# A change to a kernel

A Trainium2 kernel in raw Bass. Each change is traced through the code before it is run; then its result is given, and at the end why.

## The inputs

From the reference program:

~~~python
kernel_name = 'mk_flamingo_gated_d2_seqx_r4_a4b20e'
~~~

The reference program's inputs, by name, type and shape:

~~~text
x: float32 [16, 256, 256]
ctx_1024: float32 [16, 256, 256]
itok_BxSx2_0_63: int32 [16, 256, 2]
mask_Bx1xSxS2_ik1: int32 [16, 1, 256, 256]
g_xattn: float32 [2]
g_ffn: float32 [2]
L0_xattn_Wq: float32 [256, 256]
L0_xattn_bq: float32 [256]
L0_xattn_Wk: float32 [256, 256]
L0_xattn_bk: float32 [256]
L0_xattn_Wv: float32 [256, 256]
L0_xattn_bv: float32 [256]
L0_xattn_Wp: float32 [256, 256]
L0_xattn_bp: float32 [256]
L0_ffn_gate_w: float32 [8, 256]
L0_ffn_gate_bias: float32 [8]
L0_ffn_w1: float32 [8, 512, 256]
L0_ffn_w2: float32 [8, 256, 512]
L0_ffn_w3: float32 [8, 512, 256]
L0_ffn_sw1: float32 [512, 256]
L0_ffn_sw2: float32 [256, 512]
L0_ffn_sw3: float32 [512, 256]
L1_xattn_W_q: float32 [256, 1024]
L1_xattn_b_q: float32 [1024]
L1_xattn_W_k: float32 [256, 1024]
L1_xattn_b_k: float32 [1024]
L1_xattn_W_v: float32 [256, 1024]
L1_xattn_b_v: float32 [1024]
L1_xattn_W_o: float32 [1024, 256]
L1_xattn_b_o: float32 [256]
L1_ffn_clip_x: float32 [1]
L1_ffn_clip_down: float32 [1]
L1_ffn_w_gate: float32 [704, 256]
L1_ffn_w_up: float32 [704, 256]
L1_ffn_w_down: float32 [256, 704]
~~~

## The kernel

This version passes the check below. Parts that the changes do not touch are left out, as marked.

~~~python
import concourse.bass as bass
from concourse import mybir
from contextlib import ExitStack
import math
import numpy as np
F32 = mybir.dt.float32
F16 = mybir.dt.float16
BF16 = mybir.dt.bfloat16
I32 = mybir.dt.int32
U32 = mybir.dt.uint32
ACT = mybir.ActivationFunctionType
ALU = mybir.AluOpType
AX = mybir.AxisListType
B, S, D = 16, 256, 256
P = 128
TILES = B * S // P
KD = D // P
# ... lines 18 to 21 left out
    def __init__(self, sem, per, start=1):
        self.sem, self.per, self.start = sem, per, start
    def wait(self, eng, b, k):
        eng.wait_ge(self.sem, b * self.per + k + self.start)
class Chain:
    def __init__(self, sem, per):
        self.sem, self.per = sem, per
    def begin(self, b):
        self.b, self.k = b, 0
    def link(self, eng, ins):
        self.k += 1
        ins.then_inc(self.sem, 1)
        eng.wait_ge(self.sem, self.b * self.per + self.k)
    def end(self):
        assert self.k == self.per, (self.k, self.per)
class Scope:
    taken = []
    def __init__(self, nc, ctx, tag):
        self.nc, self.ctx, self.tag = nc, ctx, tag
    def sb(self, name, shape, dt=F32):
        return self.ctx.enter_context(self.nc.sbuf_tensor(f"{self.tag}_{name}", shape, dt))
    def ps(self, name, shape, dt=F32):
        return self.ctx.enter_context(self.nc.psum_tensor(f"{self.tag}_{name}", shape, dt))
    def sem(self, name):
        sem = self.nc.alloc_semaphore(f"{self.tag}_{name}")
        Scope.taken.append(sem)
        return sem
    def counter(self, name, per, start=1):
        sig = Counter(self.sem(name), per, start)
        if start:
            self.nc.sync.sem_inc(sig.sem, start)
        return sig
# ... lines 54 to 59 left out
def three_products(nc, out, a_hi, a_lo, b_hi, b_lo, chunks):
    n = 0
    last = None
    for kt in range(chunks):
        for a, b in ((a_hi, b_hi), (a_hi, b_lo), (a_lo, b_hi)):
            last = nc.tensor.matmul(out, a(kt), b(kt), start=(n == 0), stop=(n == 3 * chunks - 1))
            n += 1
    return last
# ... lines 68 to 116 left out
            def link(ins):
                ch.link(dve, ins)
# ... lines 119 to 153 left out
def layernorm_stats(nc, ctx, tag, X, st, mean, rstd, whole=False):
# ... lines 155 to 171 left out
            def link(ins):
                ch.link(dve, ins)
# ... lines 174 to 191 left out
def load_split(nc, ctx, tag, jobs, width, beside=None):
    s = Scope(nc, ctx, tag)
    NS = min(len(jobs), 4)
    stage = [s.sb(f"stage{i}", [P, width]) for i in range(NS)]
    loaded = [s.sem(f"loaded{i}") for i in range(NS)]
    hi_ready, lo_ready = s.sem("hi_ready"), s.sem("lo_ready")
# ... lines 198 to 243 left out
def attention0(nc, ctx, X, st, mean, rstd, ctxT_d, w_d, bias_d, consts):
# ... lines 245 to 251 left out
    W = {n: (s.sb(f"w{n}h", [P, KD * D], F16), s.sb(f"w{n}l", [P, KD * D], F16)) for n in "qkvp"}
# ... lines 253 to 335 left out
    with nc.Block() as block:
        @block.sync
        def _(sp):
            for i, n in enumerate("qkvp"):
                sp.dma_start(bias[:, i, :], bias_d[n].partition_broadcast(2)).then_inc(consts_in, 16)
            src = ctxT_d.rearrange("(k p) t -> p k t", p=P)
# ... lines 342 to 360 left out
        def _(pool):
# ... lines 362 to 375 left out
            def work(b, par):
# ... lines 377 to 379 left out
                def link(ins):
                    rope_steps.link(pool, ins)
                def rope(raw, stack, high, low, full, done):
# ... lines 383 to 396 left out
                    rows = stack[:].rearrange("p t h r -> p (t h) r")
# ... lines 398 to 411 left out
                def dots(which, stack, row, dot, done):
                    def go():
# ... lines 414 to 417 left out
                        rows, d = stack[:].rearrange("p t h r -> p (t h) r"), cr[:, which, :, :].rearrange("p t h -> p (t h)")
# ... lines 419 to 427 left out
        def _(pe):
            pe.wait_ge(cleared, CLEARED)
            pe.wait_ge(bias_steps, 4)
            def with_bias(out, which, a_hi, a_lo, j):
                n = "qkvp"[which]
                ts = slice(j * P, (j + 1) * P)
# ... lines 434 to 629 left out
        def _(dve):
# ... lines 631 to 641 left out
            def work(b, par):
# ... lines 643 to 690 left out
                def low():
                    o_hi.wait(dve, b, 1)
                    nc.vector.tensor_tensor(ol[:].rearrange("p k t -> p (k t)"), pG[:], oh[:].rearrange("p k t -> p (k t)"),
                                            ALU.subtract).then_inc(o_lo.sem, 1)
# ... lines 695 to 710 left out
def attention1(nc, ctx, X, XW, st, ctxT_d, mask_d, bias_d, consts, POS, GW, y_d):
# ... lines 712 to 747 left out
    rstd = [s.sb(f"rstd{i}", [P, 2]) for i in range(2)]
# ... lines 749 to 808 left out
    with nc.Block() as block:
        @block.sync
        def _(sp):
# ... lines 812 to 815 left out
            src = ctxT_d.rearrange("(k p) t -> p k t", p=P)
# ... lines 817 to 841 left out
        def _(pool):
# ... lines 843 to 863 left out
            def front(b, par):
                def context_low():
                    ctx_hi.wait(pool, b, 1)
                    nc.gpsimd.tensor_tensor(cl[par][:], ctxin[:], ch[par][:], ALU.subtract).then_inc(ctx_lo.sem, 1)
                def split(q):
# ... lines 869 to 874 left out
                    nc.gpsimd.tensor_tensor(KN[1][:, pr, :], k32[q % 2][:], KN[0][:, pr, :], ALU.subtract).then_inc(k_split.sem, 1)
# ... lines 876 to 892 left out
        def _(pe):
# ... lines 894 to 902 left out
            def front(b, par):
# ... lines 904 to 935 left out
                def values(n, kt):
# ... lines 937 to 942 left out
                    ts, cs = slice(j * P, (j + 1) * P), slice(half * 512, half * 512 + 512)
# ... lines 944 to 951 left out
            def back(b, par):
# ... lines 953 to 988 left out
                def project(p2):
# ... lines 990 to 992 left out
                    for j in range(2):
                        ts = slice(j * P, (j + 1) * P)
# ... lines 995 to 1005 left out
        def _(act):
            act.wait_ge(consts_in, 64)
            nc.scalar.activation(bvh[:], bvt[:], ACT.Copy).then_inc(folds, 1)
            nc.scalar.activation(bqk[:, 0, :], bqk[:, 0, :], ACT.Copy, scale=float(dh) ** -0.5).then_inc(folds, 1)
            act.wait_ge(folds, 2)
            def front(b, par):
                def context_high():
# ... lines 1013 to 1015 left out
                    nc.scalar.activation(ch[par][:], ctxin[:], ACT.Copy).then_inc(ctx_hi.sem, 1)
                def inputs():
                    f_full.wait(act, b, 1)
                    nc.scalar.activation(xh[:].rearrange("p k t -> p (k t)"), pF[par][:], ACT.Copy).then_inc(x_hi.sem, 1)
# ... lines 1020 to 1026 left out
                def values(n):
# ... lines 1028 to 1031 left out
                    nc.scalar.activation(VH[par][:, j, half * 512:half * 512 + 512], pF[(9 + n + par) % 2][:], ACT.Copy).then_inc(v_hi.sem, 1)
                return plan((0, context_high), (START, inputs), *[(QUERIES[2 * q + 1], lambda q=q: queries(q)) for q in range(4)],
                            *[(VALUES[2 * q + 1], lambda q=q: values(q)) for q in range(4)])
            def back(b, par):
# ... lines 1036 to 1042 left out
                def high(u):
# ... lines 1044 to 1047 left out
                    nc.scalar.activation(PH[p2 % 2][:, :, :, j * P:(j + 1) * P].rearrange("p a k q -> p (a k) q"),
                                         pT[u % 2][:].rearrange("p a k q -> p (a k) q"), ACT.Copy).then_inc(p_hi.sem, 1)
                def out_high(p2):
                    pv_full.wait(act, b, p2 + 1)
                    nc.scalar.activation(oh[p2 % 2][:], pO[:], ACT.Copy, scale=1.0 / LIFT).then_inc(o_hi.sem, 1)
# ... lines 1053 to 1057 left out
        def _(dve):
            dve.wait_ge(consts_in, 64)
            dve.wait_ge(folds, 2)
            nc.vector.tensor_tensor(bvl[:], bvt[:], bvh[:], ALU.subtract).then_inc(folded, 1)
# ... lines 1062 to 1064 left out
            def comb(b, par, turn):
                def link(ins):
                    comb_steps.link(dve, ins)
                def add(q):
# ... lines 1069 to 1075 left out
                    nc.vector.scalar_tensor_tensor(x, routed[par][q][:], GW[:, k, bass.ds(2 * b + j, 1)], x, ALU.mult, ALU.add).then_inc(combined.sem, 1)
# ... lines 1077 to 1096 left out
            def front(b, par):
# ... lines 1098 to 1105 left out
                def inputs():
                    x_hi.wait(dve, b, 1)
                    nc.vector.tensor_tensor(xl[:].rearrange("p k t -> p (k t)"), pF[par][:], xh[:].rearrange("p k t -> p (k t)"),
                                            ALU.subtract).then_inc(x_lo.sem, 1)
# ... lines 1110 to 1116 left out
                def queries(q):
                    q_hi.wait(dve, b, q + 1)
                    for a in range(2):
                        p2 = 2 * q + a
                        last = nc.vector.scalar_tensor_tensor(QN[1][:, p2, :], pF[(5 + q + par) % 2][:, a * S:(a + 1) * S], bqk[:, 0, p2:p2 + 1],
                                                              QN[0][:, p2, :], ALU.add, ALU.subtract)
                    last.then_inc(q_lo.sem, 1)
                def values(n):
                    j, half = n // 2, n % 2
                    cs = slice(half * 512, half * 512 + 512)
                    v_hi.wait(dve, b, n + 1)
                    nc.vector.tensor_tensor(VL[par][:, j, cs], pF[(9 + n + par) % 2][:], VH[par][:, j, cs], ALU.subtract).then_inc(v_lo.sem, 1)
# ... lines 1129 to 1131 left out
            def back(b, par):
# ... lines 1133 to 1138 left out
                def low(u):
                    p2, j = u // 2, u % 2
                    p_hi.wait(dve, b, u + 1)
                    f = "p a k q -> p (a k) q"
                    nc.vector.tensor_tensor(PL[p2 % 2][:, :, :, j * P:(j + 1) * P].rearrange(f), pT[u % 2][:].rearrange(f),
                                            PH[p2 % 2][:, :, :, j * P:(j + 1) * P].rearrange(f), ALU.subtract).then_inc(p_lo.sem, 1)
                def out_low(p2):
                    o_hi.wait(dve, b, p2 + 1)
                    nc.vector.scalar_tensor_tensor(ol[p2 % 2][:], pO[:], 1.0 / LIFT, oh[p2 % 2][:], ALU.mult, ALU.subtract).then_inc(o_lo.sem, 1)
# ... lines 1148 to 1159 left out
                        last = tile_stats(nc, X, st, 2 * b + j)
                    last.then_inc(measured.sem, 1)
                return {}, plan(*[(u, lambda u=u: maxima(u)) for u in range(UNITS)], *[(u + LAG_R, lambda u=u: inverse(u)) for u in range(UNITS)],
                            *[(u + LAG_T, lambda u=u: low(u)) for u in range(UNITS)],
                            *[(2 * p2 + LAG_PV, lambda p2=p2: out_low(p2)) for p2 in range(PAIRS)], (END, finish), (END + 1, statistics))
            batches(dve, comb, front, back)
            measured.wait(dve, B, 0)
# ... lines 1167 to 1175 stand in the diff
    stage = [s.sb(f"stage{i}", [P, KD * F0]) for i in range(NS)]
# ... lines 1177 to 1204 stand in the diff
            dve.wait_ge(gate_hi, 1)
            nc.vector.tensor_tensor(gwl[:], gin[:], gwh[:], ALU.subtract).then_inc(gate_lo, 1)
            def low(t):
                hi_ready.wait(dve, t, 1)
                nc.vector.tensor_tensor(row[t % NR][:, 1, :], xn[t % 2][:], row[t % NR][:, 0, :], ALU.subtract).then_inc(lo_ready.sem, 1)
            def keep(t):
                xt_full.wait(dve, t, 1)
                nc.vector.tensor_copy(XT[:, :, :, t * P:(t + 1) * P], pX[t % 2][:]).then_inc(xt_ready.sem, 1)
            low(0)
            for t in range(1, TILES):
                low(t)
# ... lines 1216 to 1218 left out
        def _(act):
            act.wait_ge(gate_in, 16)
            nc.scalar.activation(gwh[:], gin[:], ACT.Copy).then_inc(gate_hi, 1)
            def normalise(t):
                if t > 1:
                    lo_ready.wait(act, t, -1)
                nc.scalar.activation(xn[t % 2][:], X[:, t, :], ACT.Identity, bias=nb[:, t:t + 1], scale=rstd[:, t:t + 1]).then_inc(xn_ready.sem, 1)
            def high(t):
                xn_ready.wait(act, t, 1)
                if t >= NR:
# ... lines 1229 to 1259 stand in the diff
            def transposes(t):
                lo_ready.wait(pe, t, 1)
                if t > 1:
                    xt_ready.wait(pe, t, -1)
                for part in range(2):
                    for kt in range(KD):
                        last = nc.tensor.transpose(pX[t % 2][:, part, kt, :], row[t % NR][:, part, kt * P:(kt + 1) * P], consts[1][:])
# ... lines 1267 to 1283 stand in the diff
    BLOCKS, BT = TILES // 4, 4 * P
# ... lines 1285 to 1291 stand in the diff
    oh = [s.sb(f"oh{k}", TE) for k in range(TOPK)]
    w = s.sb("w", [P, TOPK, TILES])
    picked = s.sb("picked", TE, BF16)
    eidx = s.sb("eidx", TE)
    earlier, ones = s.sb("earlier", [P, P], BF16), s.sb("ones", [P, P], BF16)
    excl, tot = s.sb("excl", TE), s.sb("tot", TE)
    scan = (bi, cand)
    steps, more = s.sb("steps", [P, NE, TILES]), s.sb("more", [P, NE, TILES])
    tiles = s.sb("tiles", [P, NE])
    ends = [s.sb(f"ends{i}", [P, NE]) for i in range(2)]
    first = s.sb("first", [P, NE])
    posf = s.sb("posf", [P, TOPK, TILES])
    sid, tok, lane = s.sb("sid", [P, SLOT_TILES]), s.sb("tok", [P, TILES]), s.sb("lane", [P, P])
    ecmp, ef = pair[:].rearrange("p (s e) -> p s e", e=NE), s.sb("ef", [P, SLOT_TILES])
    stage = [s.sb(f"stage{q}", [P, KD * F0 // 2]) for q in range(2)]
# ... lines 1307 to 1309 left out
    eidx_i, steps_i = row_of(excl).bitcast(I32).rearrange("p (t e) -> p t e", e=NE), row_of(tot).bitcast(I32).rearrange("p (e t) -> p e t", e=NE)
    lane_i, sid_i, tok_i = whole_i[:, 0:P], whole_i[:, P:P + SLOT_TILES], whole_i[:, P + SLOT_TILES:P + SLOT_TILES + TILES]
    GROUP, MIDDLE = 4, 2048.0
    GROUPS = TOPK * TILES // GROUP
    inner, outer, rest = more[:, 0:2, :], more[:, 2:4, :], more[:, 4:6, :]
    where = [row_of(t).bitcast(F16).rearrange("p (g n) -> p g n", g=GROUP) for t in (excl, tot)]
    which = [row_of(t).bitcast(F16)[:, 0:GROUP * SLOT_TILES].rearrange("p (g n) -> p g n", g=GROUP) for t in (tmp, sc)]
    equal = row_of(steps).bitcast(F16)[:, 0:GROUP * SLOT_TILES].rearrange("p (g n) -> p g n", g=GROUP)
    pG, pU = [s.ps(f"pG{i}", [P, BT]) for i in range(2)], [s.ps(f"pU{i}", [P, BT]) for i in range(2)]
# ... lines 1319 to 1340 stand in the diff
            nc.gpsimd.iota(eidx_i, pattern=[[0, TILES], [1, NE]], base=0, channel_multiplier=0).then_inc(iotas, 1)
            nc.gpsimd.iota(tok_i, pattern=[[P, TILES]], base=0, channel_multiplier=1).then_inc(iotas, 1)
            nc.gpsimd.iota(steps_i, pattern=[[0, NE], [P, TILES]], base=0, channel_multiplier=0).then_inc(iotas, 1)
            nc.gpsimd.iota(sid_i, pattern=[[1, SLOT_TILES]], base=0, channel_multiplier=0).then_inc(iotas, 1)
            nc.gpsimd.iota(lane_i, pattern=[[1, P]], base=0, channel_multiplier=0).then_inc(iotas, 1)
            nc.gpsimd.memset(earlier[:], 0.0).then_inc(iotas, 1)
            nc.gpsimd.memset(ones[:], 1.0).then_inc(iotas, 1)
            pool.wait_ge(iotas, 7)
            nc.gpsimd.affine_select(out=earlier[:], in_=earlier[:], compare_op=ALU.is_ge, fill=1.0, base=0,
# ... lines 1350 to 1356 stand in the diff
                n, m = g // FK, g % FK
                ts, fs = slice(n * BT, (n + 1) * BT), slice(m * P, (m + 1) * P)
                for bank, W, full, free in ((pG, W1, gate_full, silu_ready), (pU, W3, up_full, h_ready)):
                    if g > 1:
                        free.wait(pe, g, -1)
                    three_products(nc, bank[g % 2][:], lambda kt: W[0][:, NE, kt, fs], lambda kt: W[1][:, NE, kt, fs],
                                   lambda kt: XT[:, 0, kt, ts], lambda kt: XT[:, 1, kt, ts], KD).then_inc(full.sem, 1)
            def down(t):
                j = t % 4
                hl_ready.wait(pe, (t // 4 + 1) * FK, 0)
                if t > 1:
                    y_out.wait(pe, t, -1)
                js = slice(j * P, (j + 1) * P)
                three_products(nc, pY[t % 2][:], lambda k: hh[:, k, js], lambda k: hl[:, k, js],
                               lambda k: W2[0][:, NE, k, :], lambda k: W2[1][:, NE, k, :], FK).then_inc(y_full.sem, 1)
# ... lines 1372 to 1377 left out
            for g in range(STEPS):
                up(g)
                if 0 < g - IDS_AT <= GROUPS:
                    identities(g - IDS_AT - 1)
                if g == COUNT_AT:
# ... lines 1383 to 1392 left out
        def _(act):
            act.wait_ge(exp_in, 1)
            nc.scalar.activation(sc[:], tmp[:], ACT.Exp).then_inc(exp_out, 1)
            def silu(g):
                gate_full.wait(act, g, 1)
                if g:
                    h_ready.wait(act, g, 0)
                nc.scalar.activation(SG[:], pG[g % 2][:], ACT.Silu).then_inc(silu_ready.sem, 1)
            def high(g):
                n, m = g // FK, g % FK
                h_ready.wait(act, g, 1)
                if n:
                    y_full.wait(act, 4 * n, 0)
                nc.scalar.activation(hh[:, m, :], h[:], ACT.Copy).then_inc(hh_ready.sem, 1)
            def weight_high(n):
                src, hi, lo = halves[n]
                act.wait_ge(staged[n % 2], 16 * (n // 2 + 1))
# ... lines 1410 to 1418 stand in the diff
            ch = Chain(route_steps, 0)
            ch.begin(0)
            def link(ins):
                ch.link(dve, ins)
            def over_e(ap):
                return ap.unsqueeze(2).broadcast_to(TE)
            def flat(t):
# ... lines 1426 to 1429 left out
            def patterns(n):
                if n > 1:
                    dve.wait_ge(hot_used, n - 1)
                link(V.tensor_tensor(equal, sid[:].unsqueeze(1).broadcast_to([P, GROUP, SLOT_TILES]),
                                     pairs(outer, n).unsqueeze(2).broadcast_to([P, GROUP, SLOT_TILES]), ALU.is_equal))
                V.tensor_tensor(where[n % 2], lane[:].unsqueeze(1).broadcast_to([P, GROUP, P]),
                                pairs(inner, n).unsqueeze(2).broadcast_to([P, GROUP, P]), ALU.is_equal)
                link(V.tensor_tensor(which[n % 2], equal, pairs(tok, n).unsqueeze(2).broadcast_to([P, GROUP, SLOT_TILES]), ALU.mult))
# ... lines 1438 to 1450 stand in the diff
                link(V.reduce_sum(sm[:], sc[:], AX.X))
                link(V.reciprocal(sm[:], sm[:]))
                link(V.tensor_tensor(sc[:], sc[:], over_e(sm[:]), ALU.mult))
                link(V.tensor_tensor(bi, sc[:], gb[:].unsqueeze(1).broadcast_to(TE), ALU.add))
            def choose(k):
                link(V.reduce_max(mx[:], bi, AX.X))
                link(V.tensor_tensor(tmp[:], bi, over_e(mx[:]), ALU.is_equal))
                link(V.scalar_tensor_tensor(flat(cand), flat(eidx), -float(NE), flat(tmp), ALU.add, ALU.mult))
                link(V.tensor_reduce(mx[:], cand, AX.X, ALU.min))
                link(V.tensor_scalar(mx[:], mx[:], float(NE), None, ALU.add))
# ... lines 1461 to 1471 left out
            def running(pair):
                src, n = (tot, 0) if pair == 0 else (scan[1], 2)
                for sh in ((1, 2), (4, 8, 16))[pair]:
                    dst = scan[n % 2]
                    V.tensor_copy(dst[:, 0:sh, :], src[:, 0:sh, :])
                    link(V.tensor_tensor(dst[:, sh:, :], src[:, sh:, :], src[:, :TILES - sh, :], ALU.add))
                    src, n = dst, n + 1
            def expert_starts():
                incl = scan[0]
                link(V.tensor_tensor(more[:], incl[:, TILES - 1, :].unsqueeze(2).broadcast_to([P, NE, TILES]), steps[:], ALU.is_gt))
                link(V.reduce_sum(tiles[:], more[:], AX.X))
                src, n = tiles, 0
                for sh in (1, 2, 4):
                    dst = ends[n % 2]
                    V.tensor_copy(dst[:, 0:sh], src[:, 0:sh])
                    link(V.tensor_tensor(dst[:, sh:], src[:, sh:], src[:, :NE - sh], ALU.add))
                    src, n = dst, n + 1
                link(V.tensor_tensor(first[:], ends[0][:], tiles[:], ALU.subtract))
                link(V.tensor_scalar(first[:], first[:], float(P), None, ALU.mult))
            def positions():
                link(V.tensor_tensor(excl[:], excl[:], scan[0][:], ALU.add))
                link(V.tensor_tensor(excl[:], excl[:], tot[:], ALU.subtract))
                link(V.tensor_tensor(excl[:], excl[:], first[:].unsqueeze(1).broadcast_to(TE), ALU.add))
# ... lines 1495 to 1501 stand in the diff
                V.scalar_tensor_tensor(inner.rearrange("p k t -> p (k t)"), outer.rearrange("p k t -> p (k t)"), -float(P),
                                       posf[:].rearrange("p k t -> p (k t)"), ALU.mult, ALU.add).then_inc(placed, 1)
                dve.wait_ge(placed, 1)
            def expert_table():
                link(V.tensor_scalar(GW[:], w[:], gates[:, 2:3], None, ALU.mult))
                link(V.tensor_tensor(ecmp, sid[:].unsqueeze(2).broadcast_to([P, SLOT_TILES, NE]),
                                     ends[0][:].unsqueeze(1).broadcast_to([P, SLOT_TILES, NE]), ALU.is_ge))
                link(V.reduce_sum(ef[:], ecmp, AX.X))
                link(V.tensor_scalar(ef[:], ef[:], float(NE - 1), None, ALU.min))
                link(V.tensor_copy(ETAB[:], ef[0:1, :]))
# ... lines 1512 to 1520 stand in the diff
                    running(0)
                elif g == COUNT_AT + 2:
# ... lines 1523 to 1531 stand in the diff
            def hidden(g):
                up_full.wait(dve, g, 1)
                silu_ready.wait(dve, g, 1)
                if g:
                    hh_ready.wait(dve, g, 0)
                    hl_ready.wait(dve, g, 0)
                V.tensor_tensor(h[:], SG[:], pU[g % 2][:], ALU.mult).then_inc(h_ready.sem, 1)
            def low(g):
                n, m = g // FK, g % FK
                hh_ready.wait(dve, g, 1)
                if n:
                    y_full.wait(dve, 4 * n, 0)
                V.tensor_tensor(hl[:, m, :], h[:], hh[:, m, :], ALU.subtract).then_inc(hl_ready.sem, 1)
            def result(t):
                y_full.wait(dve, t, 1)
                V.scalar_tensor_tensor(X[:, t, :], pY[t % 2][:], gates[:, 2:3], X[:, t, :], ALU.mult, ALU.add).then_inc(y_out.sem, 1)
# ... lines 1548 to 1558 stand in the diff
            dve.wait_ge(hot_used, GROUPS)
            V.tensor_scalar(IDS[:], pI[:], MIDDLE, None, ALU.add)
def steps_of(eng, n, step):
    step(0, 0, lambda d: d // 4, True, False)
    with eng.Fori(0, n // 4 - 1) as i:
        for u in range(1, 5):
            step(i * 4 + u, u % 4, lambda d: i + (u + d) // 4, False, False)
    for st in range(n - 3, n):
        step(st, st % 4, lambda d: (st + d) // 4, False, st == n - 1)
def mlp_phase(nc, ctx, tag, n, W1, W3, W2, consts, routed, ahead):
    ident, ident16, gates = consts[0], consts[1], consts[7]
    s = Scope(nc, ctx, tag)
    SG, h = s.sb("SG", [P, F0]), s.sb("h", [P, F0])
    hh, hl = s.sb("hh", [P, FK, P], F16), s.sb("hl", [P, FK, P], F16)
    pG, pU, pH = s.ps("pG", [P, F0]), s.ps("pU", [P, F0]), s.ps("pH", [P, FK * P])
    pY = s.ps("pY", [P, D])
    gate_full, up_full = s.counter("gate_full", 1), s.counter("up_full", 1)
    silu_ready, h_ready = s.counter("silu_ready", 1), s.counter("h_ready", 1)
    ht_full, hh_ready, hl_ready = s.counter("ht_full", 1), s.counter("hh_ready", 1), s.counter("hl_ready", 1)
    y_full, y_out = s.counter("y_full", 1), s.counter("y_out", 1)
    if routed:
        IDS, ETAB, rows_d, y_d = routed
# ... lines 1581 to 1584 left out
        pX = s.ps("pX", [P, 2, KD, P], F16)
        idx_ready = s.counter("idx_ready", 1)
        gathered = [s.counter(f"gathered{i}", 16, start=0) for i in range(4)]
        stored = [s.counter(f"stored{i}", 16) for i in range(4)]
        xt_full, xt_ready = s.counter("xt_full", 1), s.counter("xt_ready", 1)
    if ahead:
        XW, next_w_d = ahead
        stage = [s.sb(f"stage{i}", [P, KD * F0]) for i in range(2)]
        staged = [s.sem(f"staged{i}") for i in range(2)]
# ... lines 1594 to 1596 left out
        def columns(j, part):
            return XW[:, 2 * (j // 2) + part, (j % 2) * KD * F0:(j % 2 + 1) * KD * F0]
        def next_load(eng, j):
            src = next_w_d["qkvo"[j // 2]].rearrange("(k p) n -> p k n", p=P)
            k = src.shape[1] // 2
            eng.dma_start(stage[j % 2][:].rearrange("p (k n) -> p k n", k=k), src[:, (j % 2) * k:(j % 2 + 1) * k, :]).then_inc(staged[j % 2], 16)
    with nc.Block() as block:
        if routed:
            @block.gpsimd
            def _(pool):
                def next_low(j):
                    pool.wait_ge(next_hi, j + 1)
                    nc.gpsimd.tensor_tensor(columns(j, 1), stage[j % 2][:], columns(j, 0), ALU.subtract).then_inc(next_lo, 1)
                def gather(st, q):
                    nc.gpsimd.tensor_copy(idx[q][:], IDS[:, bass.ds(st, 1)]).then_inc(idx_ready.sem, 1)
                    idx_ready.wait(pool, st, 1)
                    nc.gpsimd.nop(nofuse=True)
                    nc.gpsimd.indirect_dma_start(out=xg[q][:].rearrange("p a d -> p (a d)"), out_offset=None, in_=rows_d,
# ... lines 1615 to 1626 left out
            def _(sp):
                yv = y_d.rearrange("(s p) d -> s p d", p=P)
                with sp.Fori(0, n // 4) as i:
                    for q in range(4):
                        st = i * 4 + q
                        y_out.wait(sp, st, 1)
                        sp.dma_start(yv[bass.ds(st, 1), :, :].rearrange("a p d -> (a p) d"), yb[q][:]).then_inc(stored[q].sem, 16)
                for q in range(4):
                    stored[q].wait(sp, n // 4, 0)
        @block.tensor
        def _(pe):
# ... lines 1638 to 1648 left out
            def down(st):
                e = expert(st)
                hl_ready.wait(pe, st, 1)
                y_out.wait(pe, st, 0)
                three_products(nc, pY[:], lambda k: hh[:, k, :], lambda k: hl[:, k, :],
                               lambda k: W2[0][:, e, k, :].rearrange("p a n -> p (a n)"),
                               lambda k: W2[1][:, e, k, :].rearrange("p a n -> p (a n)"), FK).then_inc(y_full.sem, 1)
            def step(st, q, turn, first, last_one):
                if routed:
# ... lines 1658 to 1662 left out
                    src = xt[q % 2]
# ... lines 1664 to 1667 left out
                for out, W, full, free in ((pG, W1, gate_full, silu_ready), (pU, W3, up_full, h_ready)):
                    free.wait(pe, st, 0)
                    three_products(nc, out[:], ah, al, lambda kt: W[0][:, e, kt, :].rearrange("p a n -> p (a n)"),
                                   lambda kt: W[1][:, e, kt, :].rearrange("p a n -> p (a n)"), KD).then_inc(full.sem, 1)
                if not first:
                    down(st - 1)
                h_ready.wait(pe, st, 1)
                hl_ready.wait(pe, st, 0)
# ... lines 1676 to 1682 left out
        def _(act):
            def step(st, q, turn, first, last_one):
                gate_full.wait(act, st, 1)
                h_ready.wait(act, st, 0)
                nc.scalar.activation(SG[:], pG[:], ACT.Silu).then_inc(silu_ready.sem, 1)
                ht_full.wait(act, st, 1)
                nc.scalar.activation(hh[:].rearrange("p k t -> p (k t)"), pH[:], ACT.Copy).then_inc(hh_ready.sem, 1)
            def next_high(j):
# ... lines 1691 to 1693 left out
                act.wait_ge(staged[j % 2], 16 * (j // 2 + 1))
                nc.scalar.activation(columns(j, 0), stage[j % 2][:], ACT.Copy).then_inc(next_hi, 1)
            if ahead:
# ... lines 1697 to 1699 left out
                for j, (i0, i1) in enumerate(SPANS):
# ... lines 1701 to 1710 left out
        def _(dve):
# ... lines 1712 to 1714 left out
            def result(st, q, it):
                y_full.wait(dve, st, 1)
                stored[q].wait(dve, it, 0)
                nc.vector.tensor_copy(yb[q][:], pY[:]).then_inc(y_out.sem, 1)
            def step(st, q, turn, first, last_one):
                if routed:
                    if first:
                        xt_copy(0, 0)
                    if not last_one:
                        up_full.wait(dve, st, 0)
                        xt_copy(st + 1, q + 1)
                up_full.wait(dve, st, 1)
                silu_ready.wait(dve, st, 1)
                ht_full.wait(dve, st, 0)
                nc.vector.tensor_tensor(h[:], SG[:], pU[:], ALU.mult).then_inc(h_ready.sem, 1)
                if not first:
                    result(st - 1, (q - 1) % 4, turn(-1))
                hh_ready.wait(dve, st, 1)
                nc.vector.tensor_tensor(hl[:].rearrange("p k t -> p (k t)"), pH[:], hh[:].rearrange("p k t -> p (k t)"),
                                        ALU.subtract).then_inc(hl_ready.sem, 1)
                if last_one:
                    result(st, q, turn(0))
            steps_of(dve, n, step)
            y_out.wait(dve, n, 0)
def moe(nc, ctx, X, XW, mean, rstd, w_d, gw_d, gb_d, next_w_d, consts, scratch, POS, GW):
    rows_d, y_d = scratch
    s = Scope(nc, ctx, "mo")
    W = {n: tuple(s.sb(f"{n}{part}", [P, NE + 1, FK if n == "w2" else KD, D if n == "w2" else F0], F16) for part in "hl")
         for n in ("w1", "w3", "w2")}
    XT = XW[:].rearrange("p (s k h) n -> p s k (h n)", s=2, k=KD)
# ... lines 1745 to 1758 stand in the diff
IT = -(-I1 // P)
LASTROWS = I1 - (IT - 1) * P
BLK = 512
QMAX = 127.0
def quant_weights(nc, ctx, wg_d, wu_d, wd_d, WG, WU, WD, sg, su, WDS, consts):
    ident, identb = consts[0], consts[2]
    s = Scope(nc, ctx, "qw")
# ... lines 1766 to 1774 left out
    pW = [s.ps(f"pW{i}", [P, KD, 4 * P], BF16) for i in range(2)]
    pD = s.ps("pD", [P, KD * P])
    loaded, padded, steps, ready, full, out = (s.sem(x) for x in ("loaded", "padded", "steps", "ready", "full", "out"))
    with nc.Block() as block:
        @block.sync
        def _(sp):
            for n, src in ((0, wg_d), (1, wu_d)):
                sp.dma_start(nat[n][:, 0:IT - 1, :], src[0:(IT - 1) * P, :].rearrange("(m p) d -> p m d", p=P)).then_inc(loaded, 16)
                sp.wait_ge(padded, n + 1)
                sp.dma_start(nat[n][0:LASTROWS, IT - 1, :], src[(IT - 1) * P:I1, :]).then_inc(loaded, 16)
# ... lines 1785 to 1791 left out
        def _(dve):
# ... lines 1793 to 1796 left out
            for src, m, r, sc, dst, cols in ((nat[0], mx[0], rv[0], sg, q[0], IT), (nat[1], mx[1], rv[1], su, q[1], IT),
                                             (natd, mxd, rvd, mxd, qd, KD)):
                ch.link(dve, V.tensor_reduce(m[:], src[:], AX.X, ALU.max, apply_absolute_value=True))
                ch.link(dve, V.tensor_scalar(sc[:], m[:], 1.0 / QMAX, None, ALU.mult))
                ch.link(dve, V.reciprocal(r[:], sc[:]))
                for i in range(cols):
                    ch.link(dve, V.tensor_scalar(src[:, i, :], src[:, i, :], r[:, i:i + 1], QMAX, ALU.mult, ALU.min))
                ch.link(dve, V.tensor_scalar(src[:], src[:], -QMAX - 1.0, ROUND, ALU.max, ALU.add))
                V.tensor_scalar(dst[:], src[:], ROUND, None, ALU.subtract).then_inc(ready, 1)
# ... lines 1806 to 1810 left out
        def _(pe):
# ... lines 1812 to 1822 left out
            for m0 in (0, 3):
                pe.wait_ge(out, n - 1)
                for m in range(m0, m0 + 3):
                    rows = min(P, I1 - m * P)
# ... lines 1827 to 1833 left out
        def _(act):
            n = 0
            for W in (WG, WU):
                for m0 in (0, 4):
                    w = min(4, IT - m0)
                    act.wait_ge(full, n + 1)
                    nc.scalar.activation(W[:, :, m0 * P:(m0 + w) * P], pW[n % 2][:, :, 0:w * P], ACT.Copy).then_inc(out, 1)
                    n += 1
            for m0 in (0, 3):
                act.wait_ge(full, n + 1)
                for m in range(m0, m0 + 3):
                    rows = min(P, I1 - m * P)
# ... lines 1846 to 1851 left out
def ffn1(nc, ctx, X, mean, rstd, w_d, clip_d, out_d, consts):
# ... lines 1853 to 1868 left out
    def scale_steps(name, which, col):
        row, top = s.sb(f"{name}row", [1, P]), s.sb(f"{name}top", [1, 1])
# ... lines 1871 to 1887 left out
    with ExitStack() as c2:
# ... lines 1889 to 1897 left out
        s.ctx = c2
        col_ready, scale_pe, scale_dve = scale_steps("a", 0, mcol[:])
        s.ctx = keep
        nc.all_engine_barrier()
        with nc.Block() as block:
            @block.sync
            def _(sp):
                sp.dma_start(clip[:, 0:1], clip_d[0].partition_broadcast(P)).then_inc(clip_in, 16)
                sp.dma_start(clip[:, 1:2], clip_d[1].partition_broadcast(P)).then_inc(clip_in, 16)
# ... lines 1907 to 1911 left out
            def _(act):
# ... lines 1913 to 1919 left out
                def keep(n, q):
                    xt_full.wait(act, n, 1)
                    nc.scalar.activation(XQT[:, :, bass.ts(n, BLK)], pX[q][:], ACT.Copy).then_inc(xt_out.sem, 1)
# ... lines 1923 to 1973 left out
    with ExitStack() as c2:
# ... lines 1975 to 1981 left out
        silu, h_ready, maxed = s2.counter("silu", IT), s2.counter("h_ready", IT), s2.counter("maxed", IT)
        with nc.Block() as block:
# ... lines 1984 to 1997 left out
            def _(act):
                act.wait_ge(scales, 2)
                with act.Fori(0, NBLK) as n:
                    for m in range(IT):
                        rows = min(P, I1 - m * P)
                        g_full.wait(act, n, m + 1)
                        h_ready.wait(act, n, max(m - 1, 0))
                        nc.scalar.activation(SG[m % 2][0:rows, :], pG[m % 2][0:rows, :], ACT.Silu, scale=sgx[0:rows, m:m + 1]).then_inc(silu.sem, 1)
            @block.vector
            def _(dve):
# ... lines 2008 to 2012 left out
                def largest(n, m):
                    h_ready.wait(dve, n, m + 1)
                    V.tensor_reduce(hmx[:, bass.ds(n, 1), m], HT[:, bass.ds(n, 1), m, :].rearrange("p a t -> p (a t)"), AX.X, ALU.max,
                                    apply_absolute_value=True).then_inc(maxed.sem, 1)
                with dve.Fori(0, NBLK) as n:
                    for m in range(IT):
                        rows = min(P, I1 - m * P)
                        u_full.wait(dve, n, m + 1)
                        silu.wait(dve, n, m + 1)
                        V.scalar_tensor_tensor(HT[0:rows, bass.ds(n, 1), m, :].rearrange("p a t -> p (a t)"), pU[m % 2][0:rows, :],
                                               sux[0:rows, m:m + 1], SG[m % 2][0:rows, :], ALU.mult, ALU.mult).then_inc(h_ready.sem, 1)
# ... lines 2024 to 2028 left out
    with ExitStack() as c2:
# ... lines 2030 to 2035 left out
        hq_ready, y_full, scaled, added = s2.counter("hq_ready", 1), s2.counter("y_full", 2), s2.counter("scaled", 2), s2.counter("added", 2)
        stored = s2.sem("stored")
        keep = s.ctx
        s.ctx = c2
        col_ready, scale_pe, scale_dve = scale_steps("b", 1, hcol[:])
        s.ctx = keep
        nc.all_engine_barrier()
        with nc.Block() as block:
            @block.vector
            def _(dve):
# ... lines 2046 to 2051 left out
                def round_block(n, q):
                    hq = HQ[q][:].rearrange("p m t -> p (m t)")
                    rounded.wait(dve, n, 1)
                    if not isinstance(n, int):
                        y_full.wait(dve, n, -2)
# ... lines 2057 to 2089 left out
            def _(pe):
                scale_pe(pe)
                with pe.Fori(0, NBLK // 2) as i:
                    for q in range(2):
                        n = i * 2 + q
                        hq_ready.wait(pe, n, 1)
                        for half in range(2):
                            scaled.wait(pe, n, 0)
                            for j in range(2):
                                t = 2 * half + j
                                for m in range(IT):
                                    rows = min(P, I1 - m * P)
# ... lines 2102 to 2111 left out
def network(nc, out_d, scratch, x_d, ctxT_d, itok_d, mask_d, g_x_d, g_f_d, w0, b0, wm, gate_w_d, gate_b_d, w1, b1, wf, clip_d):
    with ExitStack() as ctx:
        s = Scope(nc, ctx, "g")
        X = s.sb("X", [P, TILES, D])
        consts = (s.sb("ident", [P, P]), s.sb("ident16", [P, P], F16), s.sb("identb", [P, P], BF16), s.sb("is0", [P, 1]),
                  s.sb("not0", [P, 1]), None, None, s.sb("gates", [P, 4]))
        POS, GW = s.sb("POS", [P, TOPK, TILES], U32), s.sb("GW", [P, TOPK, TILES])
        st, mean, rstd = s.sb("st", [P, TILES, 6]), s.sb("mean", [P, TILES]), s.sb("rstd", [P, TILES])
# ... lines 2120 to 2131 left out
        with ExitStack() as c2:
            XW = Scope(nc, c2, "xw").sb("XW", [P, 8, TILES * P // 2], F16)
# ... lines 2134 to 2143 left out
def kernel(**inputs):
# ... lines 2145 to 2166 left out
    w1 = {n: given(f"w1{n}", v[f"L1_xattn_W_{n}"]) for n in "qkvo"}
# ... lines 2168 to 2170 left out
    scratch = (nc.dram_tensor("rows", [B * S, 2 * D], F16, kind="Internal").ap(),
# ... lines 2172 to 2176 left out
~~~

## The check

Each version is built for the chip and then run in the instruction-level simulator with its race detector on. The run must end, and the outputs must be finite and agree with the reference within bounds. A version can fail by a data race, a semaphore race, a deadlock, NaN or inf, wrong values, a read of memory that it has not written, or a refusal by the build. The simulator fills memory that was never written with NaN and refuses most reads of bytes that still belong to an earlier tile.

## Change 1, to the kernel above

~~~diff
--- before.py
+++ after.py
@@ -1167,9 +1167,9 @@
 NE, TOPK, F0 = 8, 2, 512
 FK = F0 // P
 SLOT_TILES = TOPK * TILES + NE
-def moe_router(nc, ctx, X, mean, rstd, XT, gw_d, rows_d, L, consts, jobs):
+def moe_router(nc, ctx, X, mean, rstd, XT, gw_d, gb_d, gb, rows_d, L, consts, jobs):
     s = Scope(nc, ctx, "mr")
-    NS, NR = 4, 4
+    NS, NR, NL, PIECE = 4, 4, 3, F0 // 2
     xn = [s.sb(f"xn{i}", [P, D]) for i in range(2)]
     row = [s.sb(f"row{i}", [P, 2, D], F16) for i in range(NR)]
     nb = s.sb("nb", [P, TILES])
@@ -1177,28 +1177,50 @@
     gin = s.sb("gin", [P, KD, NE])
     gwh, gwl = s.sb("gwh", [P, KD, NE], F16), s.sb("gwl", [P, KD, NE], F16)
     pX = [s.ps(f"pX{i}", [P, 2, KD, P], F16) for i in range(2)]
-    pL = [s.ps(f"pL{i}", [P, NE]) for i in range(2)]
+    pL = [s.ps(f"pL{i}", [P, NE]) for i in range(NL)]
     xn_ready, hi_ready, lo_ready = s.counter("xn_ready", 1), s.counter("hi_ready", 1), s.counter("lo_ready", 1)
     xt_full, xt_ready, l_full, l_out = s.counter("xt_full", 1), s.counter("xt_ready", 1), s.counter("l_full", 1), s.counter("l_out", 1)
     stored = [s.counter(f"stored{i}", 16) for i in range(NR)]
     nb_ready = s.sem("nb_ready")
     gate_in, gate_hi, gate_lo = s.sem("gate_in"), s.sem("gate_hi"), s.sem("gate_lo")
+    gb_in = s.sem("gb_in")
     staged, w_hi, w_lo = [s.sem(f"staged{i}") for i in range(NS)], s.sem("w_hi"), s.sem("w_lo")
+    PIECES = KD * F0 // PIECE
     rows = rows_d.rearrange("(t p) d -> t p d", p=P)
     nc.all_engine_barrier()
     with nc.Block() as block:
         @block.sync
         def _(sp):
             sp.dma_start(gin[:], gw_d.rearrange("(k p) n -> p k n", p=P)).then_inc(gate_in, 16)
-            for j, (src, hi, lo) in enumerate(jobs):
+            sp.dma_start(gb[:], gb_d.partition_broadcast(P)).then_inc(gb_in, 16)
+            def load(j):
+                src, hi, lo = jobs[j]
                 if j >= NS:
-                    sp.wait_ge(w_lo, j - NS + 1)
+                    sp.wait_ge(w_lo, PIECES * (j - NS + 1))
                 sp.dma_start(stage[j % NS][:].rearrange("p (a b) -> p a b", a=src.shape[1]), src).then_inc(staged[j % NS], 16)
+            def store(t):
+                lo_ready.wait(sp, t, 1)
+                sp.dma_start(rows[t, :, :], row[t % NR][:].rearrange("p a d -> p (a d)")).then_inc(stored[t % NR].sem, 16)
+            for j in range(NS):
+                load(j)
+            for t in range(TILES):
+                store(t)
+                if t % 4 == 3 and NS + t // 4 < len(jobs):
+                    load(NS + t // 4)
+            sp.wait_ge(gb_in, 16)
+            for q in range(NR):
+                stored[q].wait(sp, TILES // NR, 0)
         @block.gpsimd
         def _(pool):
             for j, (src, hi, lo) in enumerate(jobs):
-                pool.wait_ge(w_hi, j + 1)
-                nc.gpsimd.tensor_tensor(lo, stage[j % NS][:], hi, ALU.subtract).then_inc(w_lo, 1)
+                pool.wait_ge(staged[j % NS], 16 * (j // NS + 1))
+                for a in range(PIECES):
+                    cols = slice(a * PIECE, (a + 1) * PIECE)
+                    nc.gpsimd.tensor_copy(hi[:, cols], stage[j % NS][:, cols]).then_inc(w_hi, 1)
+                for a in range(PIECES):
+                    cols = slice(a * PIECE, (a + 1) * PIECE)
+                    pool.wait_ge(w_hi, PIECES * j + a + 1)
+                    nc.gpsimd.tensor_tensor(lo[:, cols], stage[j % NS][:, cols], hi[:, cols], ALU.subtract).then_inc(w_lo, 1)
         @block.vector
         def _(dve):
             nc.vector.scalar_tensor_tensor(nb[:], mean[:], -1.0, rstd[:], ALU.mult, ALU.mult).then_inc(nb_ready, 1)
@@ -1229,31 +1251,21 @@
                     stored[t % NR].wait(act, t // NR, 0)
                     xt_full.wait(act, t, 1 - NR)
                 nc.scalar.activation(row[t % NR][:, 0, :], xn[t % 2][:], ACT.Copy).then_inc(hi_ready.sem, 1)
-            def store(t):
-                lo_ready.wait(act, t, 1)
-                nc.scalar.dma_start(rows[t, :, :], row[t % NR][:].rearrange("p a d -> p (a d)")).then_inc(stored[t % NR].sem, 16)
             def logits(t):
                 l_full.wait(act, t, 1)
-                nc.scalar.activation(L[:, t, :], pL[t % 2][:], ACT.Copy).then_inc(l_out.sem, 1)
-            def weight_high(j):
-                src, hi, lo = jobs[j]
-                act.wait_ge(staged[j % NS], 16 * (j // NS + 1))
-                nc.scalar.activation(hi, stage[j % NS][:], ACT.Copy).then_inc(w_hi, 1)
+                nc.scalar.activation(L[:, t, :], pL[t % NL][:], ACT.Copy).then_inc(l_out.sem, 1)
             act.wait_ge(nb_ready, 1)
             normalise(0)
             high(0)
             normalise(1)
             high(1)
             for t in range(TILES):
-                store(t)
-                if t < len(jobs):
-                    weight_high(t)
                 if t + 2 < TILES:
                     normalise(t + 2)
                     high(t + 2)
-                logits(t)
-            for q in range(NR):
-                stored[q].wait(act, TILES // NR, 0)
+                if t:
+                    logits(t - 1)
+            logits(TILES - 1)
         @block.tensor
         def _(pe):
             pe.wait_ge(gate_lo, 1)
@@ -1267,17 +1279,17 @@
                 last.then_inc(xt_full.sem, 1)
             def logits(t):
                 xt_ready.wait(pe, t, 1)
-                if t > 1:
-                    l_out.wait(pe, t, -1)
+                if t >= NL:
+                    l_out.wait(pe, t, 1 - NL)
                 ts = slice(t * P, (t + 1) * P)
-                three_products(nc, pL[t % 2][:], lambda kt: XT[:, 0, kt, ts], lambda kt: XT[:, 1, kt, ts],
+                three_products(nc, pL[t % NL][:], lambda kt: XT[:, 0, kt, ts], lambda kt: XT[:, 1, kt, ts],
                                lambda kt: gwh[:, kt, :], lambda kt: gwl[:, kt, :], KD).then_inc(l_full.sem, 1)
             transposes(0)
             for t in range(1, TILES):
                 transposes(t)
                 logits(t - 1)
             logits(TILES - 1)
-def moe_shared(nc, ctx, X, XT, W1, W3, W2, consts, gb_d, L, POS, GW, ETAB, IDS, jobs):
+def moe_shared(nc, ctx, X, XT, W1, W3, W2, consts, gb, L, POS, GW, ETAB, IDS, jobs):
     ident, gates = consts[0], consts[7]
     s = Scope(nc, ctx, "ms")
     TE = [P, TILES, NE]
@@ -1285,7 +1297,6 @@
     STEPS = BLOCKS * FK
     SG, h = s.sb("SG", [P, BT]), s.sb("h", [P, BT])
     hh, hl = s.sb("hh", [P, FK, BT], F16), s.sb("hl", [P, FK, BT], F16)
-    gb = s.sb("gb", [P, NE])
     mx, sm = s.sb("mx", [P, TILES]), s.sb("sm", [P, TILES])
     sc, tmp, pair = s.sb("sc", TE), s.sb("tmp", TE), s.sb("pair", [P, SLOT_TILES * NE])
     bi, cand = (pair[:, q * TILES * NE:(q + 1) * TILES * NE].rearrange("p (t e) -> p t e", e=NE) for q in range(2))
@@ -1319,22 +1330,21 @@
     pY = [s.ps(f"pY{i}", [P, D]) for i in range(2)]
     pC = s.ps("pC", [P, 512])
     pI = s.ps("pI", [P, SLOT_TILES])
-    gb_in, iotas, route_steps, exp_in, exp_out = s.sem("gb_in"), s.sem("iotas"), s.sem("route_steps"), s.sem("exp_in"), s.sem("exp_out")
+    iotas, route_steps, exp_in, exp_out = s.sem("iotas"), s.sem("route_steps"), s.sem("exp_in"), s.sem("exp_out")
     counts_in, counted, placed = s.sem("counts_in"), s.sem("counted"), s.sem("placed")
     hot_ready, hot_used = s.sem("hot_ready"), s.sem("hot_used")
     staged, w_hi, w_lo = [s.sem(f"staged{q}") for q in range(2)], s.sem("w_hi"), s.sem("w_lo")
     halves = [(src[:, q * src.shape[1] // 2:(q + 1) * src.shape[1] // 2, :], hi[:, q * F0:(q + 1) * F0], lo[:, q * F0:(q + 1) * F0])
               for src, hi, lo in jobs for q in range(2)]
-    gate_full, up_full, silu_ready, h_ready = (s.counter(n, 1) for n in ("gate_full", "up_full", "silu_ready", "h_ready"))
-    hh_ready, hl_ready, y_full, y_out = (s.counter(n, 1) for n in ("hh_ready", "hl_ready", "y_full", "y_out"))
-    COUNT_AT, IDS_AT = 3, 11
+    gate_full, up_full, silu_ready, h_ready = (s.counter(n, 1, 0) for n in ("gate_full", "up_full", "silu_ready", "h_ready"))
+    hh_ready, hl_ready, y_full, y_out = (s.counter(n, 1, 0) for n in ("hh_ready", "hl_ready", "y_full", "y_out"))
+    COUNT_AT, IDS_AT = 4, 13
     with nc.Block() as block:
         @block.sync
         def _(sp):
-            sp.dma_start(gb[:], gb_d.partition_broadcast(P)).then_inc(gb_in, 16)
             for n, (src, hi, lo) in enumerate(halves):
                 if n > 1:
-                    sp.wait_ge(w_lo, n - 1)
+                    sp.wait_ge(w_lo, 2 * (n - 1))
                 sp.dma_start(stage[n % 2][:].rearrange("p (a b) -> p a b", a=src.shape[1]), src).then_inc(staged[n % 2], 16)
         @block.gpsimd
         def _(pool):
@@ -1350,7 +1360,8 @@
                                     pattern=[[-1, P]], channel_multiplier=1).then_inc(iotas, 1)
             for n, (src, hi, lo) in enumerate(halves):
                 pool.wait_ge(w_hi, n + 1)
-                nc.gpsimd.tensor_tensor(lo, stage[n % 2][:], hi, ALU.subtract).then_inc(w_lo, 1)
+                for cols in (slice(0, F0 // 2), slice(F0 // 2, F0)):
+                    nc.gpsimd.tensor_tensor(lo[:, cols], stage[n % 2][:, cols], hi[:, cols], ALU.subtract).then_inc(w_lo, 1)
         @block.tensor
         def _(pe):
             def up(g):
@@ -1410,9 +1421,11 @@
                 nc.scalar.activation(hi, stage[n % 2][:], ACT.Copy).then_inc(w_hi, 1)
             for g in range(STEPS):
                 silu(g)
-                for n in range(2 * g, min(2 * g + 2, len(halves))):
-                    weight_high(n)
+                if g and 2 * g - 2 < len(halves):
+                    weight_high(2 * g - 2)
                 high(g)
+                if g and 2 * g - 2 < len(halves):
+                    weight_high(2 * g - 1)
         @block.vector
         def _(dve):
             V = nc.vector
@@ -1438,13 +1451,13 @@
                 dve.sem_inc(hot_ready, 1)
             def softmax_in():
                 dve.wait_ge(iotas, 8)
-                dve.wait_ge(gb_in, 16)
                 link(V.reduce_max(mx[:], L[:], AX.X))
                 V.tensor_tensor(tmp[:], L[:], over_e(mx[:]), ALU.subtract).then_inc(exp_in, 1)
                 link(V.tensor_copy(eidx[:], eidx_i))
-                link(V.tensor_scalar(tok[:], tok_i, MIDDLE, None, ALU.subtract))
-                link(V.tensor_copy(sid[:], sid_i))
-                link(V.tensor_copy(lane[:], lane_i))
+            def numbers():
+                V.tensor_scalar(tok[:], tok_i, MIDDLE, None, ALU.subtract)
+                V.tensor_copy(sid[:], sid_i)
+                V.tensor_copy(lane[:], lane_i)
                 link(V.tensor_copy(steps[:], steps_i))
             def softmax_out():
                 dve.wait_ge(exp_out, 1)
@@ -1495,7 +1508,8 @@
                 for k in range(TOPK):
                     link(V.tensor_tensor(tmp[:], oh[k][:], excl[:], ALU.mult))
                     link(V.reduce_sum(posf[:, k, :], tmp[:], AX.X))
-                link(V.tensor_copy(POS[:], posf[:]))
+            def places():
+                V.tensor_copy(POS[:], posf[:])
                 link(V.tensor_scalar(rest, posf[:], 1.0 / P, (P - 1) / (2.0 * P), ALU.mult, ALU.subtract))
                 link(V.tensor_scalar(rest, rest, ROUND, None, ALU.add))
                 link(V.tensor_scalar(outer, rest, ROUND, None, ALU.subtract))
@@ -1512,9 +1526,12 @@
             def routing(g):
                 if g == 0:
                     softmax_out()
+                elif g == 1:
                     choose(0)
-                elif g == 1:
+                elif g == 2:
                     choose(1)
+                elif g == 3:
+                    numbers()
                 elif g == COUNT_AT:
                     counts()
                 elif g == COUNT_AT + 1:
@@ -1523,9 +1540,11 @@
                     running(1)
                 elif g == COUNT_AT + 3:
                     expert_starts()
-                elif g == COUNT_AT + 4:
+                elif g == COUNT_AT + 5:
                     positions()
                 elif g == COUNT_AT + 6:
+                    places()
+                elif g == COUNT_AT + 7:
                     expert_table()
                 elif 0 <= g - IDS_AT < GROUPS:
                     patterns(g - IDS_AT)
@@ -1548,11 +1567,11 @@
             softmax_in()
             for g in range(STEPS):
                 hidden(g)
-                routing(g)
+                low(g)
                 if g >= FK and g % FK == 0:
                     for t in range(g - 4, g):
                         result(t)
-                low(g)
+                routing(g)
             for t in range(TILES - 4, TILES):
                 result(t)
             y_out.wait(dve, TILES, 0)
@@ -1745,14 +1764,15 @@
     L = s.sb("L", [P, TILES, NE])
     ETAB = s.sb("ETAB", [1, SLOT_TILES], I32)
     IDS = s.sb("IDS", [P, SLOT_TILES], U32)
+    gb = s.sb("gb", [P, NE])
     flat = "p k n -> p (k n)"
     NOW = 9
     jobs = [(w_d[n][e].rearrange("(k p) n -> p k n", p=P), W[n][0][:, e, :, :].rearrange(flat), W[n][1][:, e, :, :].rearrange(flat))
             for e in (NE, *range(NE)) for n in ("w1", "w3", "w2")]
     with ExitStack() as c2:
-        moe_router(nc, c2, X, mean, rstd, XT, gw_d, rows_d, L, consts, jobs[:NOW])
+        moe_router(nc, c2, X, mean, rstd, XT, gw_d, gb_d, gb, rows_d, L, consts, jobs[:NOW])
     with ExitStack() as c2:
-        moe_shared(nc, c2, X, XT, W["w1"], W["w3"], W["w2"], consts, gb_d, L, POS, GW, ETAB, IDS, jobs[NOW:])
+        moe_shared(nc, c2, X, XT, W["w1"], W["w3"], W["w2"], consts, gb, L, POS, GW, ETAB, IDS, jobs[NOW:])
     with ExitStack() as c2:
         mlp_phase(nc, c2, "me", SLOT_TILES, W["w1"], W["w3"], W["w2"], consts, (IDS, ETAB, rows_d, y_d), (XW, next_w_d))
 I1 = 704
~~~

### Trace

1. The hunks in order.
- Constants: `moe_router` gains `gb_d, gb`, `NL = 3`, `PIECE = 256`.
- Router: `pL` goes from two to three PSUM tensors; new semaphore `gb_in`; `PIECES = KD * F0 // PIECE` = 2*512/256 = 4.
- Router SP: loads `gb`, takes over the stores of `row`, interleaves loads 4 to 8, ends on `gb_in` and `stored`.
- Router Pool: makes `hi` as well as `lo`, in four column pieces.
- Router Act: loses stores and `weight_high`; `logits` runs one tile later.
- Router PE: `pL[t % NL]`, `l_out` wait at distance 3.
- `moe_shared`: `gb` is passed in; eight counters get start 0; `COUNT_AT` 4, `IDS_AT` 13; `w_lo` counts two per half; Act reorders `weight_high`.
- `moe_shared` DVE: `numbers` and `places` are split out, the routing schedule shifts, and `low(g)` moves ahead of `result` and `routing`.
- `moe`: allocates `gb`.

2. Router loads. `load(j)` for j >= 4 waits `w_lo` at `PIECES * (j - NS + 1)`: j=4 needs 4, which is all four `lo` pieces of job 0; j=8 needs 20, the pieces through job 4. Pool increments `w_lo` once per piece, and before each it has waited `w_hi` at `PIECES * j + a + 1`, so the copies that read the same stage columns are finished too. Loads come at t = 3, 7, 11, 15, 19, giving j = 4..8, and `jobs[:9]` is covered. Pool waits only on `staged` and its own `w_hi`, so SP cannot be stuck behind Act here.

3. Router Pool operands: `tensor_copy` from an fp32 SBUF stage to an fp16 SBUF `hi`, then a subtract; no PSUM is involved, which is what GpSimd requires. The Trainium skill warns that consecutive Pool instructions are not a barrier between cores; the `w_hi` wait stands between each copy and its reader. Widths: `hi` is 1024 columns for w1/w3 (2*512) and for w2 (4*256), so four slices of 256 fit.

4. Do SP stores read finished rows? `store(t)` waits `lo_ready.wait(sp, t, 1)`; the DVE `low(t)` waited `hi_ready` first, so both halves of `row[t % 4]` are written. Act's rewrite at t=4 waits `stored[0]` at 16*1+1 = 17, the start of 1 plus one store. The end waits 16*8+1 = 129, eight stores. Closed.

5. Does the router's Act/PE loop close? At t, Act does `high(t+2)`, which needs `xt_full` for t+2-3 = t-1 transposes, then `logits(t-1)`. PE issues `transposes(t)` and then `logits(t-1)`; `transposes(t)` needs `lo_ready` from DVE `low(t)`, which needs `hi_ready` from `high(t)`, already issued two trips before. PE `logits(3)` waits `l_out` value 3-2+1 = 2, one output done, namely logits 0, the former holder of `pL[0]`. The last trip is t=31: Act does `logits(30)`, then `logits(31)` after the loop. No cycle.

6. `gb` is written by the SP DMA in the router, and SP waits 16 before leaving the block. `moe_shared` reads it in `softmax_out` with no wait of its own; it relies on the same block boundary by which `L` and `XT` reach `moe_shared`. How the block ends is not in the printed lines.

7. Start 0 for the eight counters. `wait` uses `b * per + k + start`, so `free.wait(pe, g, -1)` becomes g-1 with g-1 increments required; before, it was g with a seed of 1. The meaning is unchanged, and no seed is issued. Closed.

8. `moe_shared` weights. 27-9 = 18 jobs give 36 halves; STEPS = 8*4 = 32. Act handles halves 2g-2 and 2g-1 for g = 1..18, that is 0..35. SP waits `w_lo` at 2*(n-1): n=2 needs 2, both pieces of half 0. Consistent. Pool does not depend on DVE there.

9. DVE loop, new order: `hidden(g)`, `low(g)`, then the results when `g >= FK and g % FK == 0`, then `routing(g)`. Trips 0 to 3 have n=0, so `low` waits only `hh_ready` at g+1; Act `high(g)` needs only `h_ready`. These go through; nothing calls `result` in them.

10. Trip g=4: n=1, m=0. Can `low(4)` finish? It waits `hh_ready.wait(dve, 4, 1)` = 5, then `y_full.wait(dve, 4 * n, 0)` = 4. The fifth `hh_ready` comes from Act `high(4)`, which itself has `if n: y_full.wait(act, 4 * n, 0)`, i.e. 4. So four `down` calls must have finished: t = 0, 1, 2, 3.

11. What do those need? `down(t)` has `if t > 1: y_out.wait(pe, t, -1)`. For t=2 the value is 2-1+0 = 1; for t=3 it is 2. `y_out` is incremented only in `result`, by `.then_inc(y_out.sem, 1)`. With the seed gone, `y_out` is 0 until `result(0)`; with a seed it would still have been one short in the same sense.

12. Where is `result(0)` issued? In the trip g=4 loop `for t in range(g - 4, g)`, t = 0..3, which now stands after `low(g)`. Previously `low(g)` stood after it, so results 0 and 1 freed `pY` for downs 2 and 3 before `low(4)` waited. Now DVE sits in `low(4)`; its queue is in order and cannot pass the wait. PE does downs 0 and 1 (`y_full` = 2) and stops in `down(2)`. The cycle: DVE `low(4)` on Act `high(4)`; Act on `y_full` 4; PE `down(2)` on `y_out` 1; DVE `result(0)` behind `low(4)`. Where PE places the downs among its ups lies in omitted lines, but no placement helps, since downs 2 and 3 need `y_out` anyway.

13. Remaining places, briefly. `numbers` runs at g=3 and links only `steps`; the earlier writes of `tok`, `sid` and `lane` share one DVE queue and their first readers come at g=11 (`expert_table`) and g=13 (`patterns`), past the stop. `places` likewise leaves `POS` unlinked, at g=10. None of these is reached.

14. Weighing: the router traces clean. In `moe_shared` the moved `low(g)` closes a cycle at g=4 that holds on every schedule, with `y_full` at 2 of 4 and `y_out` at 0. The forecast is that the run stops there and never ends.

Verdict before the run: it deadlocks (chance of passing: 3 in 100).

### Result

The version deadlocked.

~~~text
DeadlockException: Deadlock detected!
simulate(): machine quiescent with 43 timeline(s) still parked — deadlock:
  core 0 I-4851: parked on SemWait { wait: SyncWait { sync_type: semaphore, id: 138, ant_name: Some("ms_w_lo"), wait_mode: sem_ge_imm, wait_value: Some(16), wait_reg: None }, receive_overhead_ns: 0 }
  core 0 I-4939: parked on SemWait { wait: SyncWait { sync_type: semaphore, id: 137, ant_name: Some("ms_w_hi"), wait_mode: sem_ge_imm, wait_value: Some(8), wait_reg: None }, receive_overhead_ns: 35 }
  core 0 I-5124: parked on SemWait { wait: SyncWait { sync_type: semaphore, id: 146, ant_name: Some("ms_y_out"), wait_mode: sem_ge_imm, wait_value: Some(1), wait_reg: None }, receive_overhead_ns: 29 }
[cut]
~~~

## Trying a fix

Steps 10 to 12 found this fault. The message's `ms_y_out` wait for 1 is `down(2)` on PE, and Pool's `ms_w_hi` wait for 8 fits Act stopped in `high(4)`, short of half 7. The repair puts the results ahead of `low(g)`; the message is cut.

~~~diff
--- before.py
+++ after.py
@@ -1568,8 +1568,8 @@
             for g in range(STEPS):
                 hidden(g)
-                low(g)
                 if g >= FK and g % FK == 0:
                     for t in range(g - 4, g):
                         result(t)
+                low(g)
                 routing(g)
             for t in range(TILES - 4, TILES):
~~~

Results 0 and 1 now release `pY` for downs 2 and 3, so `y_full` reaches 4 and both `high(4)` and `low(4)` proceed; `routing(g)` stays last. The risk is the left-out counting code on PE at g=4: a wait there for `routing(4)` before the downs would close another cycle. PE already reached `down(2)` without that routing, which speaks against it. The iota sources read late by `numbers` remain a smaller risk. No storage or count changes. Chance of passing: 88 in 100.

The patched version passed the check.

The run ends and passes, which confirms the cure: `result(0)` and `result(1)` no longer stand behind `low(4)`. It is one combined run; the patched version was not run on a chip. The forecast's risks on PE's counting code and the iota sources concern left-out lines. `numbers`, `places` and the start-0 counters stay; `low(g)` gives up only its place ahead of the results at trips 4, 8 and so on to 28.

## Why change 1 failed

The deciding rule is from the Trainium skill's PSUM page: the VectorE queue is strict FIFO, so a wait on DVE holds back every `result` issued behind it, also the ones that the wait itself needs. Before the change the results stood ahead of `low(g)`, and that order freed `pY` for downs 2 and 3 first. A chip would hang as well; not run.

The trace in hindsight. Steps 10 to 12 decided it. One false phrase, in step 13: "None of these is reached". `numbers` is issued at g=3, before the stop in trip 4; only the readers of `tok`, `sid` and `lane`, at g=11 and g=13, and `places` at g=10 lie beyond it.

Step 8's "Pool does not depend on DVE there" holds only for direct waits: Pool waits `w_hi` from Act, whose `silu` and `high` wait `h_ready` from DVE. Step 2's remark on SP and Act likewise holds for the `w_lo` wait alone: SP's later loads stand behind stores that wait `lo_ready`, which DVE raises after Act's `high`.

Steps 6 and 12 touched what the printed lines do not show: the block's end, and where PE issues the downs; step 12's conclusion does not depend on the latter. The patched version keeps the start-0 counters, the unlinked `POS` write and the `gb` handover, and passes, which settles those doubts for the simulator only.

To carry over. When a wait is moved ahead of other work on an in-order queue, follow what it needs through every engine and check that none of it depends on the work now queued behind it, starting at the first trip where the guarded waits become active.
